# A change to a kernel

A Trainium2 kernel in raw Bass. Each change is traced through the code before it is run; then its result is given, and at the end why.

## The inputs

The reference program's inputs, by name, type and shape:

~~~text
L0_attn_a_x: float32 [8, 512, 128]
L0_attn_a_Wq: float32 [128, 128]
L0_attn_a_bq: float32 [128]
L0_attn_a_Wk: float32 [128, 128]
L0_attn_a_bk: float32 [128]
L0_attn_a_Wv: float32 [128, 128]
L0_attn_a_bv: float32 [128]
L0_attn_a_Wo: float32 [128, 128]
L0_attn_a_bo: float32 [128]
L0_attn_a_rel_emb: float32 [32, 16]
L0_attn_b_Wq: float32 [128, 128]
L0_attn_b_bq: float32 [128]
L0_attn_b_Wk: float32 [128, 128]
L0_attn_b_bk: float32 [128]
L0_attn_b_Wv: float32 [128, 128]
L0_attn_b_bv: float32 [128]
L0_attn_b_Wp: float32 [128, 128]
L0_attn_b_bp: float32 [128]
L0_ffn_gate_w: float32 [128, 8]
L0_ffn_gate_b: float32 [8]
L0_ffn_w1: float32 [8, 128, 512]
L0_ffn_b1: float32 [8, 512]
L0_ffn_w2: float32 [8, 512, 128]
L0_ffn_b2: float32 [8, 128]
L0_ffn_ws1: float32 [128, 512]
L0_ffn_bs1: float32 [512]
L0_ffn_ws2: float32 [512, 128]
L0_ffn_bs2: float32 [128]
~~~

## The kernel

This version passes the check below. Parts that the changes do not touch are left out, as marked.

~~~python
from contextlib import ExitStack
import concourse.bass as bass
from concourse import mybir
F32 = mybir.dt.float32
F32R = mybir.dt.float32r
BF16 = mybir.dt.bfloat16
F16 = mybir.dt.float16
ALU = mybir.AluOpType
ACT = mybir.ActivationFunctionType
AX = mybir.AxisListType
P = 128
NB, SEQ, D = 8, 512, 128
KB = SEQ // P
NBLK = NB * KB
H, HD = 16, 8
HH = H // 2
NGRP = H // 4
E, NE, HID = 8, 9, 512
HC = HID // P
BUCKETS, MAX_DIST = 32, 128
NV = 3 * P
EPS = 1e-5
MASK = -1e30
# ... lines 24 to 32 stand in the diff
NEAR = TILE + FAR - 1
# ... lines 34 to 39 stand in the diff
TILES = ROUTED + NB
# ... lines 41 to 46 left out
    def __init__(self, nc, ctx, prefix, clear=False):
        self.nc, self.ctx, self.prefix, self.sems = nc, ctx, prefix, [] if clear else None
# ... lines 49 to 53 left out
    def sb(self, name, shape, dt=F32):
        return self.ctx.enter_context(self.nc.sbuf_tensor(f"{self.prefix}_{name}", shape, dt))
# ... lines 56 to 64 left out
        def sb(name, shape):
            return ctx.enter_context(nc.sbuf_tensor("gate_" + name, shape, F32))
        self.given = w["gate_w"], w["gate_b"]
# ... lines 68 to 70 left out
        self.rows = nc.dram_tensor("x_rows", (NB * SEQ, D), F32, kind="Internal").ap()
        self.cols = nc.dram_tensor("x_cols", (NB, P, SEQ), F32, kind="Internal").ap()
        self.loaded = ctx.enter_context(nc.semaphore("gate_loaded"))
class Weights:
    def __init__(self, nc, ctx):
        def sb(name, shape):
            return ctx.enter_context(nc.sbuf_tensor("held_" + name, shape, F32))
        self.of = {n: sb(n, [P, D]) for n in ("wq", "wk", "wv", "wo")}
        self.bias_q, self.bias_k = sb("bias_q", [P, 1]), sb("bias_k", [P, 1])
        self.bias_v, self.bias_o = sb("bias_v", [P, D]), sb("bias_o", [P, D])
        self.loaded, self.sets = ctx.enter_context(nc.semaphore("held_loaded")), 0
    def load(self, sp, w):
        self.sets += 1
        for n in ("wq", "wk", "wv", "wo"):
            sp.dma_start(self.of[n][:], w[n]).then_inc(self.loaded, 16)
        sp.dma_start(self.bias_q[:], w["bq"].unsqueeze(1)).then_inc(self.loaded, 16)
        sp.dma_start(self.bias_k[:], w["bk"].unsqueeze(1)).then_inc(self.loaded, 16)
        sp.dma_start(self.bias_v[:], w["bv"].partition_broadcast(P)).then_inc(self.loaded, 16)
        sp.dma_start(self.bias_o[:], w["bo"].partition_broadcast(P)).then_inc(self.loaded, 16)
# ... lines 90 to 94 left out
        self.given = rel_emb, onehot
        self.rel, self.hot = tile[:, 0:H], tile[:, H:].rearrange("b (t n) -> b t n", t=2)
        self.loaded = ctx.enter_context(nc.semaphore("relative_loaded"))
    def load(self, sp):
        sp.dma_start(self.rel, self.given[0]).then_inc(self.loaded, 16)
        sp.dma_start(self.hot, self.given[1].rearrange("t b n -> b t n")).then_inc(self.loaded, 16)
def load_constants(nc, ctx, x, resid, ident, identb, half_power, loaded, gate, held, w, relative):
    c = Core(nc, ctx, "init")
    zeroed, made = c.sem("zeroed"), c.sem("made")
    block = ctx.enter_context(nc.Block())
    rows = x.rearrange("b (k p) d -> p (b k) d", p=P)
    @block.sync
# ... lines 107 to 116 stand in the diff
        nc.gpsimd.memset(ident[:], 0.0).then_inc(zeroed, 1)
        nc.gpsimd.memset(identb[:], 0.0).then_inc(zeroed, 1)
        nc.gpsimd.memset(gate.tri[:], 1.0).then_inc(zeroed, 1)
        pool.wait_ge(zeroed, 3)
        for m in (ident, identb):
            nc.gpsimd.affine_select(out=m[:], in_=m[:], compare_op=ALU.not_equal, fill=1.0, base=0,
                                    pattern=[[-1, P]], channel_multiplier=1).then_inc(made, 1)
        nc.gpsimd.affine_select(out=gate.tri[:], in_=gate.tri[:], compare_op=ALU.is_gt, fill=0.0, base=0,
                                pattern=[[1, E], [-1, E]], channel_multiplier=0).then_inc(made, 1)
class RelativeTables:
    COPIES = 16
    def __init__(self, nc, c, given, psum, identb):
        self.nc, self.identb = nc, identb
        self.input, self.scratch = given
        self.keybias = c.sb("keybias", [P, H, NEAR], BF16)
        self.stack = c.sb("stack", [P, TILE], BF16)
        self.rowbias = c.sb("rowbias", [P, H, SEQ], BF16)
        self.far = c.sb("far", [H, 1])
# ... lines 135 to 149 stand in the diff
                          [[NV - 1, self.COPIES], [self.COPIES * NV, H], [1, width]])
# ... lines 151 to 164 stand in the diff
        for t in range(3):
            at = slice(TILE * t, TILE * (t + 1))
            pool.wait_ge(self.s["spare_zeroed"], 2 + t)
            nc.gpsimd.tensor_copy(self.stack[at, :], self.identb[at, at]).then_inc(self.s["spare_zeroed"], 1)
# ... lines 169 to 174 left out
    def link(self, dve, ins):
        self.done += 1
        ins.then_inc(self.s["vec_chain"], 1)
        dve.wait_ge(self.s["vec_chain"], self.done)
    def make_vectors(self, dve):
        nc, vec = self.nc, self.vec
        dve.wait_ge(self.s["vec_full"], 2)
        self.link(dve, nc.vector.tensor_copy(self.far[:], self.up[0:H, NV - 1:NV]))
        for t, bank in enumerate((self.up, self.down)):
            ins = nc.vector.tensor_scalar(vec[:, t, :], bank[0:H, 0:NV], self.far[:, 0:1], SCALE, ALU.subtract, ALU.mult)
# ... lines 185 to 193 stand in the diff
        nc.vector.tensor_copy(parts[:, 2, :], vec[:, 0, :]).then_inc(self.s["vec_ready"], 1)
    def banks_free(self, pe):
        pe.wait_ge(self.s["vec_chain"], 2)
# ... lines 197 to 203 left out
        for at in range(0, P, TILE):
# ... lines 205 to 210 left out
class CausalTables:
    def __init__(self, nc, c, identb):
        self.nc, self.identb = nc, identb
# ... lines 214 to 222 stand in the diff
        nc.gpsimd.memset(self.rowmask[:], 0.0).then_inc(self.zeroed, 1)
# ... lines 224 to 231 left out
    def add_bias(self, bank, col, h, width):
        return self.nc.tensor.matmul(bank[:, col:col + P], self.identb[:], self.keymask[:], start=False, stop=True,
# ... lines 234 to 241 stand in the diff
        qs, ks = c.sb("qs", [P, H, SEQ], BF16), c.sb("ks", [P, H, SEQ], BF16)
# ... lines 243 to 254 left out
        qkp = [c.sb(f"qkp{i}", [P, 3, SEQ], BF16) for i in range(2)]
# ... lines 256 to 273 left out
            yg = c.sb("yg", [P, YG, 2, KB, D])
        row_ps = [c.bank(f"row{i}") for i in range(3)]
        col_ps = [c.bank(f"col{i}") for i in range(3)]
# ... lines 277 to 284 stand in the diff
        s = {n: c.sem(n) for n in names}
        block = ctx.enter_context(nc.Block())
        SLOTS = [(1, "turn_ctx", 3, "old"), (2, "turn_out", 0, "old"), (3, "project", 0, "old"), (4, "turn_x", 0, "new2"),
# ... lines 288 to 293 stand in the diff
        EARLY = 4
# ... lines 295 to 314 left out
        def batch_of(b, which):
# ... lines 316 to 337 stand in the diff
                sp.dma_start(max_rows(par, half), zeros).then_inc(s[f"half{half}_loaded{par}"], 16)
            def load_max(number, par, half, stored):
                sp.wait_ge(s["m_stored"], stored)
# ... lines 341 to 352 left out
            def step(b, like, base):
                par = like % 2
                if 0 <= like < NB:
# ... lines 356 to 366 stand in the diff
                        sp.wait_ge(s["col_full"], b * (3 * H) + 3 * HH)
# ... lines 368 to 375 left out
                next_weights(b * SPLITS + 1, like, 1)
# ... lines 377 to 383 stand in the diff
                    load_half(m, par, 1)
# ... lines 385 to 392 stand in the diff
            sp.wait_ge(s["rows_stored"], 16 * NB)
# ... lines 394 to 397 left out
        def _(pool):
            def step(b, like, base):
# ... lines 400 to 403 left out
                if 0 <= like + 2 < NB:
                    m = b + 2
                    normalise(m)
# ... lines 407 to 412 stand in the diff
                        split_weights(b * SPLITS - 1)
# ... lines 414 to 417 left out
                    for part in range(2):
                        for which in range(1 if like < 0 else 2):
                            pool.wait_ge(s[f"part_{'qk'[which]}"], m * 3 + part + 1)
                            src, dst = ((qk32, rest), (rest, qk32))[part]
                            nc.gpsimd.tensor_tensor(dst[which][:], src[which][:], qkp[which][:, part],
# ... lines 423 to 428 stand in the diff
                        ins = nc.gpsimd.tensor_tensor(resid[:, bass.ds(m * KB + k, 1), :].squeeze(1),
# ... lines 430 to 446 left out
                nc.gpsimd.tensor_scalar(var_eps[:], meanvar[:, :, 1], EPS, None, ALU.add).then_inc(s["ln_eps"], 1)
                pool.wait_ge(s["ln_eps"], m + 1)
                nc.gpsimd.tensor_tensor(rstd[:], var_eps[:], half_power[:], ALU.pow).then_inc(s["ln_rstd"], 1)
# ... lines 450 to 471 left out
                def link(ins):
                    nonlocal count
                    count += 1
                    ins.then_inc(s["rank_chain"], 1)
                    pool.wait_ge(s["rank_chain"], count)
# ... lines 477 to 506 left out
        def _(pe):
            def products(b, h):
# ... lines 509 to 511 left out
                n = b + 1
# ... lines 513 to 519 stand in the diff
                            if x == 0 and not (b == 0 and h == 0):
                                pe.wait_ge(s["exp_done"], b * (3 * H) + 3 * (h - 1) + i + 1)
# ... lines 522 to 599 left out
            def step(b, like, base):
# ... lines 601 to 608 stand in the diff
                    if h == 0 and 0 <= like - 1 < NB:
# ... lines 610 to 617 left out
        def _(act):
# ... lines 619 to 661 left out
            def round_part(b, like, base, h):
                for which, first in ((0, 6), (1, 7)):
                    part = h - first + EARLY * (like < 0)
                    if not 0 <= part < 3:
                        continue
# ... lines 667 to 676 stand in the diff
# ... lines 677 to 688 left out
            run(step)
# ... lines 690 to 695 stand in the diff
                dve.wait_ge(s["ln_stats"], m + 1)
                if m > 0:
                    dve.wait_ge(s["xn_ready"], m)
# ... lines 699 to 719 left out
            def mix(n):
                if pending is None:
                    return
                dve.wait_ge(s[f"yg{n}_full"], 16 * 2 * KB)
                for r in range(2):
                    for k in range(KB):
                        at = KB * n + k
                        ins = nc.vector.scalar_tensor_tensor(resid[:, at, :], yg[:, n % YG, r, k, :], share[:, r, at:at + 1],
                                                             resid[:, at, :], ALU.mult, ALU.add)
                    ins.then_inc(s["mixed"], 1)
                    dve.wait_ge(s["mixed"], 2 * n + r + 1)
# ... lines 731 to 744 left out
                nc.vector.tensor_scalar(mparts[:, :, 0, :], src, -1.0, None, ALU.mult).then_inc(s["m_chain"], 1)
# ... lines 746 to 749 left out
                nc.vector.tensor_copy(mparts[:, :, 1, :], max_rest[:, 0]).then_inc(s["m_chain"], 1)
                dve.wait_ge(s["m_chain"], at + 3)
                nc.vector.tensor_tensor(max_rest[:, 1], max_rest[:, 0], mparts[:, :, 1, :], ALU.subtract).then_inc(s["m_chain"], 1)
                dve.wait_ge(s["m_chain"], at + 4)
                nc.vector.tensor_copy(mparts[:, :, 2, :], max_rest[:, 1]).then_inc(s["m_split"], 1)
# ... lines 755 to 800 left out
                    nc.vector.tensor_tensor(dst[1][:], src[1][:], qkp[1][:, part], ALU.subtract).then_inc(s["rest_k"], 1)
            MIX_AT = {0: 2, 4: 3, 6: 4, 9: 5, 13: 6}
            def prepare():
                for v in vaug:
                    nc.vector.memset(v[:, :, :, HD:32], 0.0).then_inc(s["v_set"], 1)
                dve.wait_ge(s["v_set"], 2)
                for v in vaug:
                    nc.vector.memset(v[:, :, :, HD:HD + 1], 1.0).then_inc(s["v_set"], 1)
# ... lines 809 to 816 stand in the diff
                        tables.make_vectors(dve)
# ... lines 818 to 850 left out
def ffn(nc, name, resid, ident, gate, w, yrows, wsplit, share, slotu, early, out=None, held=None, ahead=None):
    with ExitStack() as ctx:
# ... lines 853 to 858 left out
        gap, ratio, wsum = (c.sb(n, [P, NBLK]) for n in ("gap", "ratio", "wsum"))
        chosen = c.sb("chosen", [P, NBLK + 1, E], BF16)
        before, ones = c.sb("before", [P, P], BF16), c.sb("ones", [P, P], BF16)
# ... lines 862 to 864 left out
        tiles_of, first_of, end_of = (c.sb(n, [P, E]) for n in ("tiles_of", "first_of", "end_of"))
        pos = c.sb("pos", [P, NBLK, E])
        slot = c.sb("slot", [P, 2 * NBLK])
# ... lines 868 to 878 stand in the diff
# ... lines 879 to 882 left out
# ... lines 883 to 899 stand in the diff
            return slice(SEQ * b, SEQ * (b + 1))
# ... lines 901 to 904 left out
        def uses_of(i, n):
            return i // n + 1
        shared_at = 0 if early else ROUTED
        routed_at = NB if early else 0
# ... lines 909 to 918 stand in the diff
        def _(sp):
            sp.dma_start(xnT[:, tokens(0)], gate.cols[0]).then_inc(s["xT0_loaded"], 16)
            sp.dma_start(shared_w1[:].bitcast(F32), wsplit[0]).then_inc(s["shared_loaded"], 16)
# ... lines 922 to 966 left out
            for par in range(2):
                sp.wait_ge(s[f"y_stored{par}"], 16 * ((ROUTED + 1 - par) // 2))
            if out is not None:
# ... lines 970 to 976 stand in the diff
        def _(pool):
# ... lines 978 to 993 left out
# ... lines 994 to 1020 stand in the diff
# ... lines 1021 to 1042 left out
                    ids(q)
# ... lines 1044 to 1051 stand in the diff
                pe.wait_ge(s["made"], 1)
# ... lines 1053 to 1061 left out
            def order(q):
# ... lines 1063 to 1065 left out
                for j in range(CHUNK * q, CHUNK * (q + 1)):
                    if q in ACT_IDS:
                        pe.wait_ge(s["id_scaled"], CHUNK * ACT_IDS.index(q) + j - CHUNK * q + 1)
                    ins = nc.tensor.matmul(order_ps, lowhot[:, j, :], highid[:, j, :], start=(j == 0),
                                           stop=(j == 2 * NBLK - 1))
# ... lines 1071 to 1081 stand in the diff
                    return shared_w1, shared_w2
# ... lines 1083 to 1240 left out
        def _(dve):
            chained = [0]
            def link(ins):
                chained[0] += 1
                ins.then_inc(s["top_chain"], 1)
                dve.wait_ge(s["top_chain"], chained[0])
# ... lines 1247 to 1286 left out
            def experts():
                link(nc.vector.tensor_tensor(end_of[:], first_of[:], tiles_of[:], ALU.add))
                link(nc.vector.tensor_tensor(shares_of[:], end_of[:].unsqueeze(1).broadcast_to([P, ROUTED, E]), tile_no[:], ALU.is_le))
# ... lines 1290 to 1300 stand in the diff
                if i >= 2:
                    dve.wait_ge(s["hid_full"], HC * (i - 1))
                nc.vector.tensor_tensor(xl[i % 2][:], whole, xh[i % 2][:].bitcast(F32), ALU.subtract).then_inc(s["xl_ready"], 1)
            def split(i, k):
                if k in act_rounds(i):
                    dve.wait_ge(s["h_high"], rounds_before(i, k, True) + 1)
                else:
                    if i >= 2:
                        dve.wait_ge(s["out_full"], i - 1)
                    dve.wait_ge(s["gelu_done"], HC * i + k + 1)
                    nc.vector.tensor_copy(hh[i % 2][:, k, :], hid[k][:]).then_inc(s["h_high_odd"], 1)
                    dve.wait_ge(s["h_high_odd"], rounds_before(i, k, False) + 1)
                nc.vector.tensor_tensor(hl[i % 2][:, k, :], hid[k][:], hh[i % 2][:, k, :].bitcast(F32),
                                        ALU.subtract).then_inc(s["h_split"], 1)
            def bring_back(i):
                dve.wait_ge(s["back_full"], i + 1)
                if is_shared(i):
                    b = i - shared_at
                    rows = resid[:, blocks(b), :].rearrange("p k d -> p (k d)")
                    nc.vector.tensor_tensor(rows, back_ps[:], rows, ALU.add).then_inc(s["shared_added"], 1)
                else:
                    j = i - routed_at
# ... lines 1323 to 1340 stand in the diff
                for k in range(HC):
# ... lines 1342 to 1357 left out
            if early:
                for i in range(5, NB):
# ... lines 1360 to 1368 stand in the diff
                    low_part(tile_low)
# ... lines 1370 to 1382 stand in the diff
        resid = ctx.enter_context(nc.sbuf_tensor("resid", [P, NBLK, D], F32))
        ident = ctx.enter_context(nc.sbuf_tensor("ident", [P, P], F32))
        identb = ctx.enter_context(nc.sbuf_tensor("identb", [P, P], BF16))
        half_power = ctx.enter_context(nc.sbuf_tensor("half_power", [P, KB], F32))
        held = Weights(nc, ctx)
        share = ctx.enter_context(nc.sbuf_tensor("share", [P, 2, NBLK], F32))
        slotu = ctx.enter_context(nc.sbuf_tensor("slotu", [P, 2 * NBLK], mybir.dt.uint32))
# ... lines 1390 to 1405 stand in the diff
        ffn(nc, "g", resid, ident, gate, f, yrows, wsplit, share, slotu, False, out)
def distance_onehot():
# ... lines 1408 to 1413 left out
    bucket = np.where(n < exact, n, np.minimum(far, BUCKETS - 1))
# ... lines 1415 to 1428 stand in the diff
    import concourse.bacc as bacc
# ... lines 1430 to 1456 left out
    edge = given("edge", edge_rows()).bitcast(BF16)
    zeros = given("zeros", np.zeros((3, HH, SEQ // 2), np.float32)).bitcast(BF16)
# ... lines 1459 to 1462 left out
~~~

## The check

Each version is built for the chip and then run in the instruction-level simulator with its race detector on. The run must end, and the outputs must be finite and agree with the reference within bounds. A version can fail by a data race, a semaphore race, a deadlock, NaN or inf, wrong values, a read of memory that it has not written, or a refusal by the build. The simulator fills memory that was never written with NaN and refuses most reads of bytes that still belong to an earlier tile.

## Change 1, to the kernel above

~~~diff
--- before.py
+++ after.py
@@ -24,9 +24,10 @@
 SCALE = float(HD) ** -0.5
 QPARTS = [0, 0, 0, 1, 1, 2]
 KPARTS = [0, 1, 2, 0, 1, 0]
-TERMS = len(QPARTS)
+TERMS, PARTS = len(QPARTS), 3
+RUNS = [[(0, 0, 1, 3), (3, 1, 1, 2), (5, 2, 1, 1)], [(5, 0, 1, 1), (3, 0, 2, 1), (0, 0, 3, 1)]]
 ROWG = P // 2
-HALF_DMAS = 3
+HALF_DMAS = 7
 MROW = TERMS * HD
 FAR = 113
 TILE = 32
@@ -34,6 +35,7 @@
 CORNER, CORNERS = MROW + 3, KB * (P // TILE - 1)
 NPB = 8
 YG = 8
+XG = 8
 SPLITS = 3
 ROUTED = (2 * NB * SEQ + E * (SEQ - 1)) // SEQ
 SLOTB = ROUTED * KB
@@ -107,10 +109,9 @@
     def _(sp):
         sp.dma_start(resid[:, 0:KB, :], rows[:, 0:KB, :]).then_inc(loaded[0], 16)
         relative.load(sp)
-        held.load(sp, w)
-        sp.dma_start(resid[:, KB:, :], rows[:, KB:, :]).then_inc(loaded[1], 16)
-        sp.dma_start(gate.w[:], gate.given[0]).then_inc(gate.loaded, 16)
-        sp.dma_start(gate.b[:], gate.given[1].partition_broadcast(P)).then_inc(gate.loaded, 16)
+    @block.scalar
+    def _(act):
+        held.load(act, w)
     @block.gpsimd
     def _(pool):
         nc.gpsimd.memset(half_power[:], -0.5)
@@ -135,15 +136,11 @@
         self.vec = c.sb("vec", [H, 2, NV])
         self.parts = c.sb("parts", [H, 4, NV], BF16)
         self.up, self.down = psum
-        names = "vec_full vec_chain vec_ready stored row_spread key_spread far_zeroed spare_zeroed"
+        names = "vec_full vec_chain vec_ready row_vec_ready stored row_stored row_spread key_spread far_zeroed spare_zeroed"
         self.s, self.done = {n: c.sem(n) for n in names.split()}, 0
-    def store(self, sp):
-        sp.wait_ge(self.s["vec_ready"], 1)
+    def store(self, sp, t, sem):
         dst = self.scratch.rearrange("t h c n -> h t c n")
-        for t in range(4):
-            sp.dma_start(dst[:, t], self.parts[:, t, :].unsqueeze(1).broadcast_to([H, self.COPIES, NV])).then_inc(
-                self.s["stored"], 16)
-        sp.wait_ge(self.s["stored"], 64)
+        sp.dma_start(dst[:, t], self.parts[:, t, :].unsqueeze(1).broadcast_to([H, self.COPIES, NV])).then_inc(self.s[sem], 16)
     def spread(self, sp, t, tile, first, count, at, width, sem):
         for a in range(count // self.COPIES):
             src = bass.AP(self.scratch.tensor, t * H * self.COPIES * NV + P - 1 - self.COPIES * a,
@@ -151,14 +148,21 @@
             into = slice(first + self.COPIES * a, first + self.COPIES * (a + 1))
             sp.dma_start(tile[into, :, at:at + width], src).then_inc(self.s[sem], 16)
     def spread_rows(self, sp):
+        sp.wait_ge(self.s["row_vec_ready"], 1)
+        self.store(sp, 3, "row_stored")
+        sp.wait_ge(self.s["row_stored"], 16)
         self.spread(sp, 3, self.rowbias, 0, P, 2 * P, 2 * P, "row_spread")
     def spread_keys(self, sp):
+        sp.wait_ge(self.s["vec_ready"], 1)
+        for t in range(3):
+            self.store(sp, t, "stored")
+        sp.wait_ge(self.s["stored"], 48)
         for t in range(3):
             self.spread(sp, t, self.keybias, TILE * t, TILE, 0, NEAR, "key_spread")
+    def zero_rows(self, pool):
+        self.nc.gpsimd.memset(self.rowbias[:, :, 0:2 * P].bitcast(F32), 0.0).then_inc(self.s["far_zeroed"], 1)
     def zero_far(self, pool):
         nc = self.nc
-        nc.gpsimd.memset(self.rowbias[:, :, 0:2 * P], 0.0).then_inc(self.s["far_zeroed"], 1)
-        pool.wait_ge(self.s["far_zeroed"], 1)
         nc.gpsimd.memset(self.keybias[3 * TILE:, :, :], 0.0).then_inc(self.s["spare_zeroed"], 1)
         pool.wait_ge(self.s["spare_zeroed"], 1)
         nc.gpsimd.memset(self.stack[3 * TILE:, :], 0.0).then_inc(self.s["spare_zeroed"], 1)
@@ -185,9 +189,9 @@
         self.link(dve, ins)
         nc.vector.memset(vec[:, 0, 0:P - 1], MASK)
         self.link(dve, nc.vector.memset(vec[:, 1, 2 * P:], MASK))
+        nc.vector.tensor_copy(self.parts[:, 3, :], vec[:, 1, :]).then_inc(self.s["row_vec_ready"], 1)
     def make_parts(self, dve):
         nc, vec, parts = self.nc, self.vec, self.parts
-        nc.vector.tensor_copy(parts[:, 3, :], vec[:, 1, :])
         for t in range(2):
             self.link(dve, nc.vector.tensor_copy(parts[:, t, :], vec[:, 0, :]))
             self.link(dve, nc.vector.tensor_tensor(vec[:, 0, :], vec[:, 0, :], parts[:, t, :], ALU.subtract))
@@ -214,9 +218,9 @@
         self.keymask = c.sb("keymask", [P, P], BF16)
         self.rowmask = c.sb("rowmask", [P, SEQ], BF16)
         self.zeroed, self.made = c.sem("mask_zeroed"), c.sem("mask_made")
-    def store(self, sp):
+    def spread_rows(self, sp):
         pass
-    spread_rows = spread_keys = look_up = make_vectors = make_parts = banks_free = store
+    spread_keys = look_up = make_vectors = make_parts = banks_free = zero_rows = spread_rows
     def zero_far(self, pool):
         nc = self.nc
         nc.gpsimd.memset(self.keymask[:], 0.0).then_inc(self.zeroed, 1)
@@ -234,8 +238,8 @@
                                      skip_group_check=True)
     def row_bias(self, h, width):
         return self.rowmask[:, SEQ - width:]
-def attention(nc, name, resid, ident, identb, half_power, gate, held, edge, relative, scratch, maxima, zeros, loaded, whole=None,
-              wsplit=None, pending=None):
+def attention(nc, name, resid, ident, identb, half_power, gate, held, edge, relative, scratch, maxima, zeros, loaded, x=None,
+              whole=None, wsplit=None, pending=None):
     with ExitStack() as ctx:
         c = Core(nc, ctx, name, clear=relative is not None)
         scale = 1.0 if relative else SCALE
@@ -277,8 +281,8 @@
         out_ps = c.bank("out")
         work = c.bank("work")
         tables = RelativeTables(nc, c, relative, row_ps[0:2], identb) if relative else CausalTables(nc, c, identb)
-        names = ("edges_loaded v_set bq_scaled ln_stats ln_mv ln_eps ln_rstd xn_ready part_q part_k rest_q rest_k "
-                 "q_written k_written half0_loaded0 half1_loaded0 half0_loaded1 half1_loaded1 row_full row_read m_chain m_split m_stored m_loaded col_full exp_done "
+        names = ("edges0_loaded edges1_loaded v_set bq_scaled ln_stats ln_mv ln_eps ln_rstd xn_ready part_q part_k rest_q rest_k "
+                 "q_written0 q_written1 q_written2 k_written0 k_written1 k_written2 half0_loaded0 half1_loaded0 half0_loaded1 half1_loaded1 row_full row_read m_chain m_split m_stored m_loaded col_full exp_done "
                  " pv_done out_read work_full work_read r_ready bias_added w_high w_split xl_ready raw_loaded raw_high raw_low halves_stored mixed "
                  "g_stats g_mv g_eps g_rstd gx_ready rows_stored cols_stored compared rank_chain ranked").split()
         names += [f"yg{b}_full" for b in range(NB)] if pending is not None else []
@@ -288,6 +292,9 @@
                  (5, "turn_max", 1, "cur"), (6, "q", 0, "new2"), (7, "k", 0, "new2"), (8, "turn_ctx", 0, "cur"),
                  (9, "turn_ctx", 1, "cur"), (10, "v", 0, "new"), (11, "turn_max", 0, "new"), (12, "gate_turn", 0, "old"), (13, "turn_ctx", 2, "cur"),
                  (14, "gate", 0, "old")]
+        def load_x(sp, n):
+            at = slice(KB * n, KB * (n + 1))
+            sp.dma_start(resid[:, at, :], x.rearrange("b (k p) d -> p (b k) d", p=P)[:, at, :]).then_inc(loaded[n], 16)
         def valid(b, which):
             n = {"old": b - 1, "cur": b, "new": b + 1, "new2": b + 2}[which]
             return 0 <= n < NB
@@ -316,22 +323,32 @@
             return b + {"old": -1, "cur": 0, "new": 1, "new2": 2}[which]
         @block.sync
         def _(sp):
-            for par in range(2):
+            def load_edges(par):
                 for which, tile in enumerate((qs, ks)):
-                    sp.dma_start(tile[ROWG * par + MROW:ROWG * (par + 1), :, :],
-                                 edge[which].unsqueeze(1).broadcast_to([ROWG - MROW, H, SEQ])).then_inc(s["edges_loaded"], 16)
+                    sp.dma_start(tile[ROWG * par + MROW:ROWG * (par + 1), :, :], edge[which]).then_inc(s[f"edges{par}_loaded"], 16)
+            load_edges(0)
+            if loaded:
+                load_x(sp, 1)
             def store_parts(m, par, which, part):
                 sp.wait_ge(s[f"part_{'qk'[which]}"], m * 3 + part + 1)
-                for t, used in enumerate((QPARTS, KPARTS)[which]):
-                    if used == part:
-                        sp.dma_start(scratch[par, which, t].rearrange("d h n -> h d n"),
-                                     qkp[which][:, part]).then_inc(s[f"{'qk'[which]}_written"], 16)
+                sp.dma_start(scratch[par, which, part].rearrange("d h n -> h d n"),
+                             qkp[which][:, part]).then_inc(s[f"{'qk'[which]}_written{part}"], 16)
+            def load_run(m, par, which, run, heads, half):
+                term, part, parts, repeats = RUNS[which][run]
+                for p in range(part, part + parts):
+                    sp.wait_ge(s[f"{'qk'[which]}_written{p}"], (m + 1) * 16)
+                dst = (qs, ks)[which][ROWG * par + HD * term:ROWG * par + HD * (term + parts * repeats), heads, :]
+                of = scratch[par, which, part:part + parts, :, heads, :]
+                if repeats > 1:
+                    of = of.broadcast_to([repeats, HD, heads.stop - heads.start, SEQ])
+                else:
+                    of = of.rearrange("t d h n -> (t d) h n")
+                sp.dma_start(dst, of).then_inc(s[f"half{half}_loaded{par}"], 16)
             def load_half(m, par, half):
                 heads = slice(HH * half, HH * (half + 1))
-                for which, dst in enumerate((qs, ks)):
-                    sp.wait_ge(s[f"{'qk'[which]}_written"], (m + 1) * 16 * TERMS)
-                    of = scratch[par, which, :, :, heads, :].rearrange("t d h n -> (t d) (h n)")
-                    sp.dma_start(dst[ROWG * par:ROWG * par + TERMS * HD, heads, :], of).then_inc(s[f"half{half}_loaded{par}"], 16)
+                for run in range(PARTS):
+                    for which in range(2):
+                        load_run(m, par, which, run, heads, half)
             def max_rows(par, half):
                 return qs[ROWG * par + MROW:ROWG * par + MROW + 3, HH * half:HH * (half + 1), :]
             def clear_max(par, half):
@@ -356,11 +373,26 @@
                     load_max(number_of(like, base, "turn_max", 1), par, 1, b * 32 + 32)
                 next_weights(b * SPLITS, like, 0)
                 if like == -2:
-                    tables.store(sp)
                     tables.spread_rows(sp)
-                if 0 <= like + 2 < NB:
+                    for part in range(PARTS):
+                        for which in range(2):
+                            store_parts(0, par, which, part)
+                        if part > 0:
+                            for which in range(2):
+                                load_run(0, par, which, part - 1, slice(0, H), 0)
+                    for half in range(2):
+                        for which in range(2):
+                            load_run(0, par, which, PARTS - 1, slice(HH * half, HH * (half + 1)), half)
+                    load_edges(1)
+                    tables.spread_keys(sp)
+                    if loaded:
+                        for n in range(2, NB):
+                            load_x(sp, n)
+                        sp.dma_start(gate.w[:], gate.given[0]).then_inc(gate.loaded, 16)
+                        sp.dma_start(gate.b[:], gate.given[1].partition_broadcast(P)).then_inc(gate.loaded, 16)
+                elif 0 <= like + 2 < NB:
                     m = b + 2
-                    for part in range(3):
+                    for part in range(PARTS):
                         for which in range(2):
                             store_parts(m, par, which, part)
                     if like >= 0:
@@ -377,7 +409,7 @@
                 if like >= 1:
                     sp.wait_ge(s["work_read"], number_of(like, base, "gate_turn", 0) + 1)
                     sp.dma_start(gate.cols[b - 1], gxT[:]).then_inc(s["cols_stored"], 16)
-                if 0 <= like + 2 < NB:
+                if -1 <= like and like + 2 < NB:
                     if like >= 0:
                         sp.wait_ge(s["col_full"], b * (3 * H) + 3 * H)
                         clear_max(par, 1)
@@ -385,8 +417,6 @@
                 next_weights(b * SPLITS + 2, like, 2)
                 if whole is not None and like == NB - 2:
                     store_halves(2 * NE - 1)
-                if like == -2:
-                    tables.spread_keys(sp)
                 if like == -1:
                     load_max(number_of(like, base, "turn_max", 0), 1 - par, 0, 16)
             run(step)
@@ -407,6 +437,7 @@
                     if like == -2:
                         held.ready(pool)
                         nc.gpsimd.tensor_scalar(bias_qs[:], bias_q[:], scale, None, ALU.mult).then_inc(s["bq_scaled"], 1)
+                        tables.zero_rows(pool)
                     if like >= 0:
                         low_of_x(m, number_of(like, base, "turn_x", 0))
                     if whole is not None and 1 <= like:
@@ -423,6 +454,7 @@
                                                     ALU.subtract).then_inc(s[f"rest_{'qk'[which]}"], 1)
                     if like == -2:
                         gather_rows(1, 1, 2)
+                        pool.wait_ge(s["rest_q"], 2)
                         tables.zero_far(pool)
                     pool.wait_ge(s["xn_ready"], m + 1)
                     for k in range(KB):
@@ -513,7 +545,8 @@
                 if h % HH == 0 and has_cols:
                     pe.wait_ge(s["m_loaded"], b * 32 + (h // HH + 1) * 16)
                 if h % HH == 0 and has_rows:
-                    pe.wait_ge(s[f"half{h // HH}_loaded{1 - par}"], (n // 2 * HALF_DMAS + 2) * 16)
+                    runs = 2 if n % 2 == 0 and h == HH else 2 * PARTS
+                    pe.wait_ge(s[f"half{h // HH}_loaded{1 - par}"], (n // 2 * HALF_DMAS + runs) * 16)
                 for i in range(3):
                     for x, ((cblk, col, width), (rblk, rcol, rwidth)) in enumerate(zip(COLBANKS[i], ROWBANKS[i])):
                         if has_cols:
@@ -601,8 +634,9 @@
                 par = like % 2
                 if like == -1:
                     tables.banks_free(pe)
-                    pe.wait_ge(s["edges_loaded"], 64)
+                    pe.wait_ge(s["edges0_loaded"], 32)
                 if like == 0:
+                    pe.wait_ge(s["edges1_loaded"], 32)
                     tables.keys_ready(pe)
                 for h in range(H):
                     products(b, h)
@@ -667,10 +701,10 @@
                     m = b + 2
                     if part == 0:
                         act.wait_ge(s["work_read"], number_of(like, base, "qk"[which], 0) + 1)
-                        if not (isinstance(m, int) and m == 0):
-                            act.wait_ge(s[f"{'qk'[which]}_written"], m * 16 * TERMS)
                     else:
                         act.wait_ge(s[f"rest_{'qk'[which]}"], m * 2 + part)
+                    if m > 0:
+                        act.wait_ge(s[f"{'qk'[which]}_written{part}"], m * 16)
                     src = (qk32[which], rest[which], qk32[which])[part]
                     nc.scalar.copy(qkp[which][:, part], src[:]).then_inc(s[f"part_{'qk'[which]}"], 1)
             def step(b, like, base):
@@ -690,6 +724,8 @@
         @block.vector
         def _(dve):
             def norm_stats(m):
+                if loaded:
+                    dve.wait_ge(loaded[m], 16)
                 for k in range(KB):
                     ins = nc.vector.bn_stats(stats[:, k, :], resid[:, bass.ds(m * KB + k, 1), :].squeeze(1))
                 ins.then_inc(s["ln_stats"], 1)
@@ -809,8 +845,6 @@
             def step(b, like, base):
                 par = like % 2
                 if like < 0:
-                    if loaded:
-                        dve.wait_ge(loaded[like + 2], 16)
                     mix(like + 2)
                     norm_stats(b + 2)
                     if like == -2:
@@ -868,11 +902,13 @@
         sloti, highi, lowi = (c.sb(n, [P, 2 * NBLK], mybir.dt.int32) for n in ("sloti", "highi", "lowi"))
         high, low = c.sb("high", [P, 2 * NBLK]), c.sb("low", [P, 2 * NBLK])
         expert, experti = c.sb("expert", [P, ROUTED]), c.sb("experti", [P, ROUTED], mybir.dt.int32)
-        lowhot = c.sb("lowhot", [P, 2 * NBLK, P], F16)
-        highhot = c.sb("highhot", [P, 2 * NBLK, SLOTB], F16)
-        highid = c.sb("highid", [P, 2 * NBLK, SLOTB], F16)
+        room = c.sb("room", [P, NBLK * (P + 2 * SLOTB)])
+        at_high, at_id = NBLK * P, NBLK * (P + SLOTB)
+        lowhot = room[:, 0:at_high].bitcast(F16).rearrange("p (n l) -> p n l", l=P)
+        highhot = room[:, at_high:at_id].bitcast(F16).rearrange("p (n h) -> p n h", h=SLOTB)
+        highid = room[:, at_id:].bitcast(F16).rearrange("p (n h) -> p n h", h=SLOTB)
         index = c.sb("index", [P, SLOTB], mybir.dt.uint32)
-        xg = [c.sb(f"xg{i}", [P, KB, D]) for i in range(3)]
+        xg = [c.sb(f"xg{i}", [P, KB, D]) for i in range(XG)]
         xh, xl = ([c.sb(f"{n}{i}", [P, SEQ], F32R) for i in range(2)] for n in ("xh", "xl"))
         w1 = [c.sb(f"w1_{i}", [P, 2, HID], F32R) for i in range(2)]
         w2 = [c.sb(f"w2_{i}", [P, 2, HC, D], F32R) for i in range(2)]
@@ -883,17 +919,21 @@
         hh, hl = ([c.sb(f"{n}{i}", [P, HC, SEQ], F32R) for i in range(2)] for n in ("hh", "hl"))
         outT = [c.sb(f"outT{i}", [P, SEQ]) for i in range(2)]
         yrow = [c.sb(f"yrow{i}", [P, KB, D]) for i in range(2)]
-        yg = [c.sb(f"yg{i}", [P, 2, KB, D]) for i in range(3)] if out is not None else None
+        yg = room[:, 0:2 * NBLK * D].rearrange("p (b r k d) -> p b r k d", b=NB, r=2, k=KB)
+        ordered, lower, upper = c.sb("ordered", [P, 2, NBLK]), c.sb("lower", [P, NBLK]), c.sb("upper", [P, NBLK])
+        first_share, part = c.sb("first_share", [P, 2, NBLK]), c.sb("part", [P, 2, 2, NBLK])
+        stored, storedi = c.sb("stored", [P, 2, 2]), c.sb("storedi", [P, 2, 2], mybir.dt.int32)
         hid_ps = [c.bank(f"hid{i}") for i in range(HC)]
         out_ps, turn_ps, back_ps, route_ps = c.bank("out"), c.bank("turn"), c.bank("back"), c.bank("route")
         rank_ps = route_ps[:, 0:(NBLK + 1) * E]
         order_ps = route_ps[:, (NBLK + 1) * E:(NBLK + 1) * E + SLOTB]
         names = ("zeroed made want_set top_chain gap_ready ratio_ready chosen_ready rank_full expert_ready "
-                 "low_ready high_ready id_made id_scaled order_full index_ready slots_ready shared_loaded xg0_full xg1_full xg2_full "
+                 "low_ready high_ready id_made id_scaled order_full index_ready slots_ready shared_loaded "
                  "w1_0_full w1_1_full w2_0_full w2_1_full bias0_full bias1_full bias2_full xg_turned xh_ready xl_ready "
                  "hid_full gelu_done h_high h_high_odd h_split out_full outT_ready back_full yrow_ready y_stored0 y_stored1 shared_added "
-                 "yg0_full yg1_full yg2_full mixed").split() + (["out_stored"] if out is not None else [])
-        names += [f"xT{b}_loaded" for b in range(NB)]
+                 "mixed rows_awaited").split() + (["out_stored"] if out is not None else [])
+        names += [f"xT{b}_loaded" for b in range(NB)] + [f"xg{i}_full" for i in range(XG)]
+        names += [f"{which}_full{b}" for which in ("low_rows", "high_rows") for b in range(NB)] if out is not None else []
         s = {n: c.sem(n) for n in names}
         block = ctx.enter_context(nc.Block())
         def tokens(b):
@@ -909,10 +949,15 @@
         def is_shared(i):
             return shared_at <= i < shared_at + NB
         def act_rounds(i):
-            return (0, 1, 2, 3) if early and is_shared(i) else (0, 2)
+            return ((0, 1, 2, 3) if early else (0, 1, 2)) if is_shared(i) else (0, 2)
         def rounds_before(i, k, own):
             mine = lambda n: [x for x in range(HC) if (x in act_rounds(n)) == own]
             return sum(len(mine(n)) for n in range(i)) + len([x for x in mine(i) if x < k])
+        MIXES = {2: [(0, 0), (1, 0)], 3: [(2, 0), (3, 0)], 4: [(4, 0), (5, 0)], 5: [(6, 0), (7, 0), (0, 1)],
+                 6: [(1, 1), (2, 1)], 7: [(3, 1), (4, 1)], 8: [(5, 1), (6, 1), (7, 1)]}
+        MIX_ORDER = [m for at in sorted(MIXES) for m in MIXES[at]]
+        def mixes_at(i):
+            return MIXES.get(i - ROUTED, [])
         CHUNK = NBLK // 2
         POOL_IDS, ACT_IDS = (0, 2), (1, 3)
         @block.sync
@@ -970,7 +1015,7 @@
                 rows = out.rearrange("b (k p) d -> p (b k) d", p=P)
                 for b in range(NB):
                     sp.wait_ge(s["shared_added"], b + 1)
-                    sp.wait_ge(s["mixed"], 2 * b + 2)
+                    sp.wait_ge(s["mixed"], MIX_ORDER.index((b, 1)) + 1)
                     sp.dma_start(rows[:, blocks(b), :], resid[:, blocks(b), :]).then_inc(s["out_stored"], 16)
                 sp.wait_ge(s["out_stored"], 16 * NB)
         @block.gpsimd
@@ -994,27 +1039,27 @@
             def gather_x(i):
                 if i == 0:
                     pool.wait_ge(s["index_ready"], 1)
-                if i >= 3:
-                    pool.wait_ge(s["xg_turned"], i - 2)
+                if i >= XG:
+                    pool.wait_ge(s["xg_turned"], i - XG + 1)
                 for k in range(KB):
                     n = KB * i + k
                     nc.gpsimd.indirect_dma_start(
-                        out=xg[i % 3][:, k, :], out_offset=None, in_=gate.rows,
-                        in_offset=bass.IndirectOffsetOnAxis(ap=index[:, n:n + 1], axis=0)).then_inc(s[f"xg{i % 3}_full"], 16)
-            def gather_y(b):
+                        out=xg[i % XG][:, k, :], out_offset=None, in_=gate.rows,
+                        in_offset=bass.IndirectOffsetOnAxis(ap=index[:, n:n + 1], axis=0)).then_inc(s[f"xg{i % XG}_full"], 16)
+            def gather_y(b, r):
                 if b == 0:
                     for par in range(2):
-                        pool.wait_ge(s[f"y_stored{par}"], 16 * ((ROUTED + 1 - par) // 2))
-                    pool.wait_ge(s["slots_ready"], 1)
-                if b >= 3:
-                    pool.wait_ge(s["mixed"], 2 * (b - 2))
-                    pool.wait_ge(s[f"yg{b % 3}_full"], 16 * 2 * KB * (b // 3))
-                for r in range(2):
-                    for k in range(KB):
-                        n = r * NBLK + KB * b + k
-                        nc.gpsimd.indirect_dma_start(
-                            out=yg[b % 3][:, r, k, :], out_offset=None, in_=yrows,
-                            in_offset=bass.IndirectOffsetOnAxis(ap=slotu[:, n:n + 1], axis=0)).then_inc(s[f"yg{b % 3}_full"], 16)
+                        least = SEQ * NB // SEQ // 2 if r == 0 else SEQ * NB // SEQ
+                        tiles = pool.value_load(storedi[0:1, r, par:par + 1], min_val=16 * least,
+                                                max_val=16 * ((ROUTED + 1) // 2))
+                        pool.wait_ge(s[f"y_stored{par}"], tiles)
+                        pool.sem_inc(s["rows_awaited"], 1)
+                for k in range(KB):
+                    n = r * NBLK + KB * b + k
+                    nc.gpsimd.indirect_dma_start(
+                        out=yg[:, b, r, k, :], out_offset=None, in_=yrows,
+                        in_offset=bass.IndirectOffsetOnAxis(ap=slotu[:, n:n + 1], axis=0)).then_inc(
+                        s[f"{('low', 'high')[r]}_rows_full{b}"], 16)
             def low_of_shared(b):
                 pool.wait_ge(s["xh_ready"], b + 1)
                 nc.gpsimd.tensor_tensor(xl[b % 2][:], xnT[:, tokens(b)], xh[b % 2][:].bitcast(F32),
@@ -1044,8 +1089,10 @@
             for j in range(2 if early else 0, ROUTED):
                 gather_x(j)
             if out is not None:
-                for b in range(NB):
-                    gather_y(b)
+                pool.wait_ge(s["slots_ready"], 1)
+                for r in range(2):
+                    for b in range(NB):
+                        gather_y(b, r)
         @block.tensor
         def _(pe):
             def ranks():
@@ -1071,11 +1118,11 @@
                 if q == 3:
                     ins.then_inc(s["order_full"], 1)
             def turn_gathered(j):
-                pe.wait_ge(s[f"xg{j % 3}_full"], 16 * KB * uses_of(j, 3))
+                pe.wait_ge(s[f"xg{j % XG}_full"], 16 * KB * uses_of(j, XG))
                 if j > 0:
                     pe.wait_ge(s["xl_ready"], routed_at + j)
                 for k in range(KB):
-                    ins = nc.tensor.transpose(turn_ps[:, P * k:P * (k + 1)], xg[j % 3][:, k, :], ident[:])
+                    ins = nc.tensor.transpose(turn_ps[:, P * k:P * (k + 1)], xg[j % XG][:, k, :], ident[:])
                 ins.then_inc(s["xg_turned"], 1)
             def weights(i):
                 if is_shared(i):
@@ -1290,11 +1337,25 @@
                 link(nc.vector.tensor_reduce(expert[:], shares_of[:], AX.X, ALU.add))
                 link(nc.vector.tensor_scalar(expert[:], expert[:], float(E - 1), 1.0, ALU.min, ALU.add))
                 nc.vector.tensor_copy(experti[:], expert[:]).then_inc(s["expert_ready"], 1)
+            def tiles_stored():
+                link(nc.vector.tensor_scalar(stored[:, :, 0], end_of[:, E - 2:E], 1.0, None, ALU.add))
+                link(nc.vector.tensor_copy(stored[:, :, 1], end_of[:, E - 2:E]))
+                link(nc.vector.tensor_copy(storedi[:], stored[:]))
+                link(nc.vector.tensor_scalar(storedi[:], storedi[:], 1, None, ALU.logical_shift_right))
+                link(nc.vector.tensor_scalar(storedi[:], storedi[:], 4, None, ALU.logical_shift_left))
             def shares():
                 dve.wait_ge(s["ratio_ready"], 2)
                 link(nc.vector.tensor_scalar(wsum[:], ratio[:], 1.0, None, ALU.add))
-                link(nc.vector.reciprocal(share[:, 0], wsum[:]))
-                link(nc.vector.tensor_tensor(share[:, 1], ratio[:], share[:, 0], ALU.mult))
+                link(nc.vector.reciprocal(first_share[:, 0], wsum[:]))
+                link(nc.vector.tensor_tensor(first_share[:, 1], ratio[:], first_share[:, 0], ALU.mult))
+                both = slot[:].rearrange("p (r n) -> p r n", r=2)
+                nc.vector.tensor_tensor(lower[:], both[:, 0], both[:, 1], ALU.is_lt)
+                link(nc.vector.tensor_tensor(upper[:], both[:, 0], both[:, 1], ALU.is_ge))
+                for r, mine in enumerate((lower, upper)):
+                    nc.vector.tensor_tensor(part[:, r, 0], first_share[:, 0], mine[:], ALU.mult)
+                    ins = nc.vector.tensor_tensor(part[:, r, 1], first_share[:, 1], (upper, lower)[r][:], ALU.mult)
+                link(ins)
+                link(nc.vector.tensor_tensor(share[:], part[:, :, 0], part[:, :, 1], ALU.add))
             def low_part(i):
                 dve.wait_ge(s["xh_ready"], i + 1)
                 whole = xnT[:, tokens(i - shared_at)] if is_shared(i) else turn_ps[:]
@@ -1323,18 +1384,23 @@
                     if j >= 2:
                         dve.wait_ge(s[f"y_stored{j % 2}"], 16 * (j // 2))
                     nc.vector.tensor_copy(yrow[j % 2][:].rearrange("p k d -> p (k d)"), back_ps[:]).then_inc(s["yrow_ready"], 1)
-            def mix(b):
-                dve.wait_ge(s["shared_added"], b + 1)
-                dve.wait_ge(s[f"yg{b % 3}_full"], 16 * 2 * KB * uses_of(b, 3))
-                for r in range(2):
-                    for k in range(KB):
-                        n = KB * b + k
-                        ins = nc.vector.scalar_tensor_tensor(resid[:, n, :], yg[b % 3][:, r, k, :], share[:, r, n:n + 1],
-                                                             resid[:, n, :], ALU.mult, ALU.add)
-                    ins.then_inc(s["mixed"], 1)
-                    dve.wait_ge(s["mixed"], 2 * b + r + 1)
+            mixes = [0]
+            def mix(b, r, added):
+                if added:
+                    dve.wait_ge(s["shared_added"], b + 1)
+                dve.wait_ge(s[f"{('low', 'high')[r]}_rows_full{b}"], 16 * KB)
+                for k in range(KB):
+                    n = KB * b + k
+                    ins = nc.vector.scalar_tensor_tensor(resid[:, n, :], yg[:, b, r, k, :], share[:, r, n:n + 1],
+                                                         resid[:, n, :], ALU.mult, ALU.add)
+                ins.then_inc(s["mixed"], 1)
+                mixes[0] += 1
+                dve.wait_ge(s["mixed"], mixes[0])
             def index_made():
-                nc.vector.tensor_copy(slotu[:], slot[:]).then_inc(s["slots_ready"], 1)
+                both = slot[:].rearrange("p (r n) -> p r n", r=2)
+                nc.vector.tensor_tensor(ordered[:, 0], both[:, 0], both[:, 1], ALU.min)
+                link(nc.vector.tensor_tensor(ordered[:, 1], both[:, 0], both[:, 1], ALU.max))
+                nc.vector.tensor_copy(slotu[:].rearrange("p (r n) -> p r n", r=2), ordered[:]).then_inc(s["slots_ready"], 1)
                 dve.wait_ge(s["order_full"], 1)
                 nc.vector.tensor_scalar(index[:], order_ps, float(MID), None, ALU.add).then_inc(s["index_ready"], 1)
             def tile(i):
@@ -1360,9 +1426,10 @@
                     tile(i)
                 bring_back(NB - 2)
                 bring_back(NB - 1)
+            if out is not None:
+                tiles_stored()
             shares()
             low_part(routed_at)
-            MIXES = {ROUTED + 4 + b: b for b in range(4)} if out is not None else {}
             for i in range(routed_at, TILES):
                 tile_low = i + 1 if i > routed_at else None
                 if tile_low is not None and tile_low < TILES:
@@ -1370,13 +1437,14 @@
                 tile(i)
                 if i == routed_at:
                     low_part(i + 1)
-                if i in MIXES:
-                    mix(MIXES[i])
+                if out is not None:
+                    for b, r in mixes_at(i):
+                        mix(b, r, i >= ROUTED + b + 2)
             bring_back(TILES - 2)
             bring_back(TILES - 1)
             if out is not None:
-                for b in range(len(MIXES), NB):
-                    mix(b)
+                for b, r in mixes_at(TILES):
+                    mix(b, r, True)
 def hybrid(nc, x, a, m, f, rel_emb, onehot, edge, zeros, out):
     nc.disable_value_cache = True
     with ExitStack() as ctx:
@@ -1390,16 +1458,16 @@
         gate = Gate(nc, ctx, f)
         yrows = nc.dram_tensor("y_rows", (ROUTED * SEQ, D), F32, kind="Internal").ap()
         wsplit = nc.dram_tensor("w_halves", (2 * NE, P, 2, HID), F32, kind="Internal").ap()
-        scratch = nc.dram_tensor("qk_parts", (2, 2, TERMS, HD, H, SEQ), BF16, kind="Internal").ap()
+        scratch = nc.dram_tensor("qk_parts", (2, 2, PARTS, HD, H, SEQ), BF16, kind="Internal").ap()
         maxima = nc.dram_tensor("maxima", (2, 3 * HH, SEQ), BF16, kind="Internal").ap()
         vectors = nc.dram_tensor("bias_vectors", (4, H, 16, NV), BF16, kind="Internal").ap()
-        loaded = [ctx.enter_context(nc.semaphore(n)) for n in ("first_loaded", "rest_loaded")]
+        loaded = [ctx.enter_context(nc.semaphore(n)) for n in [f"x{b}_loaded" for b in range(NB)]]
         with ExitStack() as outer:
             relative = RelativeInput(nc, outer, rel_emb, onehot)
             with ExitStack() as first:
                 load_constants(nc, first, x, resid, ident, identb, half_power, loaded, gate, held, a, relative)
             attention(nc, "a", resid, ident, identb, half_power, gate, held, edge[0], (relative, vectors), scratch, maxima, zeros,
-                      loaded, f["whole"], wsplit)
+                      loaded, x, f["whole"], wsplit)
         ffn(nc, "f", resid, ident, gate, f, yrows, wsplit, share, slotu, True, held=held, ahead=m)
         attention(nc, "m", resid, ident, identb, half_power, gate, held, edge[1], None, scratch, maxima, zeros, None,
                   pending=(yrows, slotu, share))
@@ -1415,14 +1483,14 @@
     return (bucket[:, None, :] == np.arange(BUCKETS)[None, :, None]).astype(np.float32)
 def edge_rows():
     import numpy as np
-    rows = np.zeros((2, 2, ROWG - MROW, SEQ), np.float32)
+    rows = np.zeros((2, 2, ROWG - MROW, H, SEQ), np.float32)
     rows[:, 1, 0:3] = 1.0
-    corner = rows[0, :, CORNER - MROW:CORNER - MROW + CORNERS].reshape(2, KB, P // TILE - 1, KB, P // TILE, TILE)
+    corner = np.zeros((2, KB, P // TILE - 1, KB, P // TILE, TILE), np.float32)
     for j in range(KB):
         for t in range(1, P // TILE):
             corner[0, j, t - 1, j, t - 1] = MASK
             corner[1, j, t - 1, j, t:] = 1.0
-    rows[0, :, CORNER - MROW:CORNER - MROW + CORNERS] = corner.reshape(2, CORNERS, SEQ)
+    rows[0, :, CORNER - MROW:CORNER - MROW + CORNERS] = corner.reshape(2, CORNERS, 1, SEQ)
     return (rows.view(np.uint32) >> 16).astype(np.uint16).view(np.float32)
 def kernel(**inputs):
     import numpy as np
~~~

### Trace

1. Hunks in order.
- Constants: PARTS=3, `RUNS`, HALF_DMAS 3→7, XG=8.
- `load_constants`: weights load on the scalar queue; x blocks 1–7 and gate loads leave it.
- `RelativeTables`: `store` per t, new `row_vec_ready`, `row_stored`, `zero_rows`.
- `CausalTables`: stub aliases renamed.
- `attention`: `load_x`, edges split per parity, q/k parts stored once and loaded by runs, changed waits in pool, PE, ACT and DVE.
- `ffn`: `room` holds the one-hots and then `yg`; xg has 8 slots; slots sorted into low and high; `storedi` gives a register wait; new mix schedule.
- `hybrid` and `edge_rows`: scratch shape, `loaded` list, edge shape.

2. Do the runs cover the terms? QPARTS is 0,0,0,1,1,2; q runs give terms 0–2 part 0, 3–4 part 1, 5 part 2. KPARTS is 0,1,2,0,1,0; k runs give term 5 part 0, terms 3–4 parts 0–1, terms 0–2 parts 0–2. The row ranges 8·term match. The source `[1,8,8,512]` broadcast to `[3,8,8,512]` has the elements of dst `[24,8,512]`. Differing ranks were already passed to this call: a `[128,512]` qkp went to a `[16,8,512]` scratch view.

3. Half counters. For batch 0, runs 0 and 1 go over all heads on half0 (4 increments) and run 2 gives 2 to each half: half0=6, half1=2. PE waits n=0: h=0 → 6, h=8 → 2, with half0 already waited. Batch 2 adds one clear and six runs: half0 13=7+6, half1 9=7+2. Batch 1: 6 each; batch 3: 13. All match `(n // 2 * HALF_DMAS + runs) * 16`, and each wait asks for the whole total.

4. Can `qkp` or DRAM scratch be overwritten early? ACT waits `q_written{part}` ≥ 16m before writing part for m, which is stores 0..m−1 complete. Scratch[par] of batch m−2 is rewritten at step b=m−2; before that sp passes `load_max(..., b * 32 + 32)`, waiting on maxima of batch b. Those come out of row products that waited both half semaphores. The reads have landed.

5. Edges. `edges0_loaded` 32 is two DMAs, waited at like −1 where batch 0's rows are multiplied; `edges1_loaded` 32 at like 0, before batch 1's. The shape `[16,H,SEQ]` equals dst rows 48..63. `corner` of 2·4·3·4·4·32 reshapes to (2,12,1,512) and broadcasts over H. Rows 3..14 take it; row 15 stays zero.

6. Does the sp queue at like −2 deadlock? It waits `row_vec_ready`, then q/k parts, then `vec_ready`. DVE reaches `make_vectors` after `norm_stats(0)`, whose `loaded[0]` is issued in `load_constants`. The old sp waited `vec_ready` before the first q/k store, so `make_parts` did not hang on those stores. `norm_stats(1)` needs `loaded[1]`, issued before step −2. Blocks 2–7 and the gate come after `spread_keys`; batch 2 is first normalised at like 0. No cycle is visible. Calls to `make_parts` stand in lines left out.

7. Tables. `parts[:, 3]` is copied after the linked mask memset of `vec[:, 1]`, and sp waits for that copy's increment. `row_stored` 16 is one DMA; `stored` 48 is three. `zero_rows` writes columns 0–255 as 128 fp32 words; the spread writes 256–511. `far_zeroed` still reaches 1, and `spare_zeroed` keeps 1, 2 and up. `rest_q` reaches 2 from the pool loop just above its new wait. Causal stubs take one argument as called.

8. Weights on ACT: the Trainium skill puts DMAs from ACT and SP on hardware descriptor generation, so the issue is legal. The semaphore total is the same eight increments.

9. Space. ROUTED=12280//512=23, SLOTB=92. `room` is 32·312·4=39936 B, equal to the three former tiles (16384+11776+11776). xg grows 10240 B and the new small tiles 1312 B, 11552 in all. The `g` call drops a 12288 B yg, so it shrinks; `f` gains 11552, below what passing `g` carried over `f`. Whether lines left out allocate more under `early` is not shown.

10. Does `yg` (32768 B) in `room` overwrite live one-hots? The order matmuls read them; `order_full` comes on the last, DVE waits it, then `index_ready`, which pool waits in `gather_x(0)`. Every gather_y follows on pool. The writers of `highid` precede those matmuls. Ordered.

11. xg slots. i=8 waits `xg_turned` 1; i=22 waits 15, i.e. tile 14, the former holder of slot 6. PE waits 64·(j//8+1). Right.

12. `storedi`. Column r=0 is the end tile of expert 6, r=1 of expert 7. Even tiles are (end+1)>>1, odd end>>1, times 16. Low slots belong to experts ≤ 6, so they lie below that end: 4096 distinct rows need ≥8 tiles, ≥4 per parity, hence the minimum 64; total ≥16 tiles gives 128; maximum 12·16=192. Bounds hold.

13. Is `storedi` written before pool reads it? `slots_ready` may come earlier than `tiles_stored`, a real suspicion. But pool first finishes `gather_x(22)`, waiting `xg_turned` 15; PE got there by waiting `xl_ready` ≥14, which DVE raises in `low_part` calls after `tiles_stored`, itself linked by waits. So the write is ordered.

14. Low gathers run while later y tiles may still be stored. The rows addressed lie in finished tiles: in-order stores per parity, with DVE's `y_stored` wait leaving one in flight each. By bytes there is no race. If the detector counted `in_=yrows` as a whole-tensor read, it would object; nothing printed shows it does so.

15. Shares. part[r=0] = first·(s0<s1) + second·(s0≥s1), the weight of the smaller slot; r=1 the converse. `slotu` is min, max. Attention `m` uses the same `slotu` and `share`, so both consumers agree.

16. Mix schedule, g. At i=25: (0,0) waits `shared_added` 1, brought back as tile 23 if `tile(i)` brings back i−2, as the two closing calls imply; (1,0) goes before its add, which DVE applies later after the `mixed` wait. At i=28: (6,0),(7,0),(0,1). Final key 8 is i=31: (5,1),(6,1),(7,1). Sixteen mixes, each once. Output of b=0 waits mixed ≥ 9, which is (0,1). Routed tile 22 is brought back at i=24, so the first low wait at 25 can be met; pool has nothing after the gathers. The sp store position is left out.

17. `act_rounds` for late shared tiles is (0,1,2); `split` and `rounds_before` share it. ACT's use is left out, but it already handled a per-tile set.

18. Weighing: no printed line yields a certain fault. The riskiest new access is the early low-row gather, closed by `pool.wait_ge(s[f"y_stored{par}"], tiles)`; next is the `storedi` read, closed by `pool.wait_ge(s["xg_turned"], i - XG + 1)`. The residual risk is a data race reported on `yrows`, then a hang in unseen sp code. The forecast is a pass.

Verdict before the run: it passes the check (chance of passing: 77 in 100).

### Result

The version passed the check. It also gave the right result on a Trainium2 chip.

## Why change 1 passed

A near version failed with a data race:

~~~text
RaceCondition: Serialization hazard (Pool instruction with Q7 core 6 writing SBUF partitions 96-111 then Pool instruction with Q7 core 0 writing SBUF partitions 96-111): the earlier instruction is Pool instruction #19 and engine Pool is only synchronized with Pool instructions through #18 when the current instruction issues; two Q7 cores both reading, or both writing, the same 16 SBUF partitions at the same time can corrupt data and hang the Pool engine (seen on trn2 hardware). Make the Pool engine wait for the earlier instruction's completion before it issues the current one.
Earlier instruction:
[cut]
~~~

From that version to this one:

~~~diff
--- before.py
+++ after.py
@@ -164,5 +164,4 @@
     def zero_far(self, pool):
         nc = self.nc
-        pool.wait_ge(self.s["far_zeroed"], 1)
         nc.gpsimd.memset(self.keybias[3 * TILE:, :, :], 0.0).then_inc(self.s["spare_zeroed"], 1)
         pool.wait_ge(self.s["spare_zeroed"], 1)
@@ -456,4 +455,5 @@
                     if like == -2:
                         gather_rows(1, 1, 2)
+                        pool.wait_ge(s["rest_q"], 2)
                         tables.zero_far(pool)
                     pool.wait_ge(s["xn_ready"], m + 1)
~~~

The easiest break was the first memset in `zero_far`. `keybias[3 * TILE:, :, :]` starts at partition 96, so Q7 core 0 writes 96–111. The batch-0 subtracts run on whole tiles from partition 0, so there core 6 writes 96–111. The GPSIMD page says consecutive Pool instructions are no barrier between cores; the message states the rule for two cores writing the same 16 partitions.

The near version waited only on `far_zeroed`. Its memset now sits in `zero_rows`, ahead of the subtracts, so that wait says nothing of them. The first subtract is covered indirectly: ACT waits on `rest_q` 1 before the `part_q` increment that Pool awaits next. The second has no such return. That fits "#19" against "#18"; the pair is likely, since the message is cut.

In this version `pool.wait_ge(s["rest_q"], 2)` waits for the second subtract. It also covers the `rowbias` memset: each core finishes its share of that before its subtracts. Dropping the `far_zeroed` wait is therefore safe.

In the kernel before the change, the `rowbias` memset came after the subtracts with the same core map, and the `far_zeroed` wait directly after it covered both.

The trace in hindsight. The pass was reached without the decisive check. Step 7 counted "`rest_q` reaches 2 from the pool loop just above its new wait", which shows only that the wait can be met. It never asked why the wait is there, and step 18 ranked the `yrows` gather and `storedi` instead. Recounted and right: 39936, 11552 and 12288 bytes, half counts 13 and 9, sixteen mixes, 9 for block 0, 64/128/192.

Steps 6, 9, 16 and 17 leaned partly on left-out lines. The pass settles the space doubt of step 9, the detector doubt of step 14 and the hang doubts of steps 6 and 16 for this build and simulator run.

To carry over. When a change moves a Pool memset, and the wait after it used to cover earlier Pool work, list the Pool instructions now between them.
